# Expert and combine stage: a starting increment on the recycling semaphores, with their wait values shifted to match

A Trainium2 kernel in raw Bass, reviewed for correctness before it was run.

## The reference

~~~python
import numpy as np
import jax
import jax.numpy as jnp
def _softmax(x, axis=-1):
    return jax.nn.softmax(x, axis=axis)
def _gelu(x):
    return jax.nn.gelu(x, approximate=True)
def _silu(x):
    return jax.nn.silu(x)
def _sigmoid(x):
    return jax.nn.sigmoid(x)
def _layernorm(x, axis=-1, eps=1e-05):
    m = jnp.mean(x, axis=axis, keepdims=True)
    v = jnp.var(x, axis=axis, keepdims=True)
    return (x - m) / jnp.sqrt(v + eps)
def _scatter_add(tgt, idx, src, axis=0):
    return tgt.at[idx].add(src)
def _segment_sum(src, seg, n):
    return jax.ops.segment_sum(src, seg, n)
kernel_name = 'mk_decoder_preln_d1_seqx_r4_9b3c09'
def setup_inputs(seed: int=0):
    np.random.seed(seed)
    _w = jnp.asarray
    def _rec_inputs():
        import jax
        import jax.numpy as jnp
        _rk = jax.random.key(seed)
        x = -0.0005146 + 1 * jax.random.normal(jax.random.fold_in(_rk, 1), (8, 512, 256), jnp.float32)
        _lenS = 512 - jax.random.randint(jax.random.fold_in(_rk, 7), (8,), 0, max(1, 512 // 4) + 1, jnp.int32)
        _lenS2 = 1601 - jax.random.randint(jax.random.fold_in(_rk, 8), (8,), 0, max(1, 1601 // 4) + 1, jnp.int32)
        _ctx_768P = jax.random.normal(jax.random.fold_in(_rk, 11), (8, 16, 192), jnp.float32)
        _ctx_768c = jax.random.dirichlet(jax.random.fold_in(_rk, 511), 0.3 * jnp.ones((16,), jnp.float32), (8, 1601))
        _ctx_768t = jnp.einsum('bsk,bkd->bsd', _ctx_768c, _ctx_768P)
        _ctx_768t = _ctx_768t * jax.lax.rsqrt(jnp.mean(jnp.square(_ctx_768t)) + 1e-12) * 0.953939
        ctx_768 = -0.00040386 + 0.999972 * (_ctx_768t + 0.3 * jax.random.normal(jax.random.fold_in(_rk, 611), (8, 1601, 192), jnp.float32))
        _validS = jnp.arange(512)[None, :] < _lenS[:, None]
        _validS2 = jnp.arange(1601)[None, :] < _lenS2[:, None]
        _causal = jnp.tril(jnp.ones((512, 512), dtype=bool))
        mask_BxS2_bk0 = jnp.logical_not(jnp.broadcast_to(_validS2[:, :], (8, 1601)))
        return (x, ctx_768, mask_BxS2_bk0)
    x, ctx_768, mask_BxS2_bk0 = _rec_inputs()
    def _L0_attn_setup():
        import jax, jax.numpy as jnp
        import numpy as np
        B, S, D = (4, 512, 256)
        H = 16
        HS = D // H
        SCALE = HS ** 0.5
        key = jax.random.key(seed)
        ks = jax.random.split(key, 9)
        std = 1.0 / np.sqrt(D)
        def lin(kw, kb, fan_in, fan_out):
            w = jax.random.uniform(kw, (fan_in, fan_out), minval=-std, maxval=std, dtype=jnp.float32)
            b = jax.random.uniform(kb, (fan_out,), minval=-std, maxval=std, dtype=jnp.float32)
            return (w, b)
        Wq, bq = lin(ks[0], ks[1], D, D)
        Wk, bk = lin(ks[2], ks[3], D, D)
        Wv, bv = lin(ks[4], ks[5], D, D)
        Wm, bm = lin(ks[6], ks[7], D, D)
        x = jax.random.normal(ks[8], (B, S, D), dtype=jnp.float32)
        return {'x': x, 'Wq': Wq, 'bq': bq, 'Wk': Wk, 'bk': bk, 'Wv': Wv, 'bv': bv, 'Wm': Wm, 'bm': bm}
    _L0_attn_all = _L0_attn_setup()
    _L0_attn_in = {k: v for k, v in _L0_attn_all.items() if k in ('Wq', 'bq', 'Wk', 'bk', 'Wv', 'bv', 'Wm', 'bm')}
    del _L0_attn_all
    def _L0_xattn_setup():
        import jax, jax.numpy as jnp
        import numpy as np
        DIM_IN, DIM_LAT, DIM_HEAD = (192, 256, 64)
        INNER = max(DIM_LAT, DIM_IN)
        HEADS = INNER // DIM_HEAD
        SCALE = DIM_HEAD ** (-0.5)
        RMS_EPS = 1e-08
        LN_EPS = 1e-05
        def layernorm(x, g, b):
            mu = jnp.mean(x, axis=-1, keepdims=True)
            var = jnp.mean((x - mu) ** 2, axis=-1, keepdims=True)
            return (x - mu) * jax.lax.rsqrt(var + LN_EPS) * g + b
        def rmsnorm(x, gamma):
            norm = jnp.sqrt(jnp.sum(x * x, axis=-1, keepdims=True)) * x.shape[-1] ** (-0.5)
            return x / jnp.maximum(norm, RMS_EPS) * gamma
        key = jax.random.key(seed)
        ks = jax.random.split(key, 12)
        b, n, m = (4, 1024, 128)
        x = jax.random.normal(ks[0], (b, n, DIM_IN), jnp.float32)
        latents = jax.random.normal(ks[1], (b, m, DIM_LAT), jnp.float32)
        mask = jax.random.randint(ks[2], (b, n), 0, 2).astype(bool)
        s = lambda k, sh, fan: jax.random.normal(k, sh, jnp.float32) * fan ** (-0.5)
        return {'x': x, 'latents': latents, 'mask': mask, 'ln_x_g': jnp.ones((DIM_IN,), jnp.float32), 'ln_x_b': jnp.zeros((DIM_IN,), jnp.float32), 'ln_l_g': jnp.ones((DIM_LAT,), jnp.float32), 'ln_l_b': jnp.zeros((DIM_LAT,), jnp.float32), 'qn_g': jnp.ones((DIM_HEAD,), jnp.float32), 'kn_g': jnp.ones((DIM_HEAD,), jnp.float32), 'Wq': s(ks[3], (INNER, DIM_LAT), DIM_LAT), 'Wkv': s(ks[4], (2 * INNER, DIM_IN), DIM_IN), 'Wlkv': s(ks[5], (2 * INNER, DIM_LAT), DIM_LAT), 'Wo': s(ks[6], (DIM_LAT, INNER), INNER), 'bo': jnp.zeros((DIM_LAT,), jnp.float32)}
    _L0_xattn_all = _L0_xattn_setup()
    _L0_xattn_in = {k: v for k, v in _L0_xattn_all.items() if k in ('ln_x_g', 'ln_x_b', 'ln_l_g', 'ln_l_b', 'qn_g', 'kn_g', 'Wq', 'Wkv', 'Wlkv', 'Wo', 'bo')}
    del _L0_xattn_all
    def _L0_ffn_setup():
        import jax, jax.numpy as jnp
        import numpy as np
        B, S, D, H, E, K = (4, 512, 256, 1024, 8, 2)
        CAPACITY_FACTOR = 1.5
        C = int(CAPACITY_FACTOR * B * S * K / E)
        key = jax.random.key(seed)
        ks = jax.random.split(key, 6)
        x = jax.random.normal(ks[0], (B, S, D), dtype=jnp.float32)
        w_router = jax.random.normal(ks[1], (D, E), dtype=jnp.float32) * 0.02
        w1 = jax.random.normal(ks[2], (E, D, H), dtype=jnp.float32) * 0.02
        b1 = jnp.zeros((E, H), dtype=jnp.float32)
        w2 = jax.random.normal(ks[3], (E, H, D), dtype=jnp.float32) * 0.02
        b2 = jnp.zeros((E, D), dtype=jnp.float32)
        return {'x': x, 'w_router': w_router, 'w1': w1, 'b1': b1, 'w2': w2, 'b2': b2}
    _L0_ffn_all = _L0_ffn_setup()
    _L0_ffn_in = {k: v for k, v in _L0_ffn_all.items() if k in ('w_router', 'w1', 'b1', 'w2', 'b2')}
    del _L0_ffn_all
    return {'x': x, 'ctx_768': ctx_768, 'mask_BxS2_bk0': mask_BxS2_bk0, 'L0_attn_Wq': _L0_attn_in['Wq'], 'L0_attn_bq': _L0_attn_in['bq'], 'L0_attn_Wk': _L0_attn_in['Wk'], 'L0_attn_bk': _L0_attn_in['bk'], 'L0_attn_Wv': _L0_attn_in['Wv'], 'L0_attn_bv': _L0_attn_in['bv'], 'L0_attn_Wm': _L0_attn_in['Wm'], 'L0_attn_bm': _L0_attn_in['bm'], 'L0_xattn_ln_x_g': _L0_xattn_in['ln_x_g'], 'L0_xattn_ln_x_b': _L0_xattn_in['ln_x_b'], 'L0_xattn_ln_l_g': _L0_xattn_in['ln_l_g'], 'L0_xattn_ln_l_b': _L0_xattn_in['ln_l_b'], 'L0_xattn_qn_g': _L0_xattn_in['qn_g'], 'L0_xattn_kn_g': _L0_xattn_in['kn_g'], 'L0_xattn_Wq': _L0_xattn_in['Wq'], 'L0_xattn_Wkv': _L0_xattn_in['Wkv'], 'L0_xattn_Wlkv': _L0_xattn_in['Wlkv'], 'L0_xattn_Wo': _L0_xattn_in['Wo'], 'L0_xattn_bo': _L0_xattn_in['bo'], 'L0_ffn_w_router': _L0_ffn_in['w_router'], 'L0_ffn_w1': _L0_ffn_in['w1'], 'L0_ffn_b1': _L0_ffn_in['b1'], 'L0_ffn_w2': _L0_ffn_in['w2'], 'L0_ffn_b2': _L0_ffn_in['b2']}
def reference(x, ctx_768, mask_BxS2_bk0, L0_attn_Wq, L0_attn_bq, L0_attn_Wk, L0_attn_bk, L0_attn_Wv, L0_attn_bv, L0_attn_Wm, L0_attn_bm, L0_xattn_ln_x_g, L0_xattn_ln_x_b, L0_xattn_ln_l_g, L0_xattn_ln_l_b, L0_xattn_qn_g, L0_xattn_kn_g, L0_xattn_Wq, L0_xattn_Wkv, L0_xattn_Wlkv, L0_xattn_Wo, L0_xattn_bo, L0_ffn_w_router, L0_ffn_w1, L0_ffn_b1, L0_ffn_w2, L0_ffn_b2):
    import jax
    import jax.numpy as jnp
    def _L0_attn_ref(x, Wq, bq, Wk, bk, Wv, bv, Wm, bm):
        import jax, jax.numpy as jnp
        import numpy as np
        B, S, D = (4, 512, 256)
        H = 16
        HS = D // H
        SCALE = HS ** 0.5
        bs, seq, _ = x.shape
        def heads(w, b):
            return (x @ w + b).reshape(bs, seq, H, HS).transpose(0, 2, 1, 3)
        q = heads(Wq, bq)
        k = heads(Wk, bk)
        v = heads(Wv, bv)
        scores = jnp.einsum('bhqd,bhkd->bhqk', q, k) / SCALE
        causal_mask = jnp.arange(seq)[None, :] > jnp.arange(seq)[:, None]
        scores = jnp.where(causal_mask, jnp.float32(-1000000000000.0), scores)
        probs = jax.nn.softmax(scores, axis=-1)
        attn = jnp.einsum('bhqk,bhkd->bhqd', probs, v)
        attn = attn.transpose(0, 2, 1, 3).reshape(bs, seq, H * HS)
        return attn @ Wm + bm
    def _L0_xattn_ref(x, latents, mask, ln_x_g, ln_x_b, ln_l_g, ln_l_b, qn_g, kn_g, Wq, Wkv, Wlkv, Wo, bo):
        import jax, jax.numpy as jnp
        import numpy as np
        DIM_IN, DIM_LAT, DIM_HEAD = (192, 256, 64)
        INNER = max(DIM_LAT, DIM_IN)
        HEADS = INNER // DIM_HEAD
        SCALE = DIM_HEAD ** (-0.5)
        RMS_EPS = 1e-08
        LN_EPS = 1e-05
        def layernorm(x, g, b):
            mu = jnp.mean(x, axis=-1, keepdims=True)
            var = jnp.mean((x - mu) ** 2, axis=-1, keepdims=True)
            return (x - mu) * jax.lax.rsqrt(var + LN_EPS) * g + b
        def rmsnorm(x, gamma):
            norm = jnp.sqrt(jnp.sum(x * x, axis=-1, keepdims=True)) * x.shape[-1] ** (-0.5)
            return x / jnp.maximum(norm, RMS_EPS) * gamma
        b, n, _ = x.shape
        m = latents.shape[1]
        xn = layernorm(x, ln_x_g, ln_x_b)
        ln = layernorm(latents, ln_l_g, ln_l_b)
        q = ln @ Wq.T
        kv = jnp.concatenate([xn @ Wkv.T, ln @ Wlkv.T], axis=1)
        k, v = (kv[..., :INNER], kv[..., INNER:])
        split_heads = lambda t: t.reshape(t.shape[0], t.shape[1], HEADS, DIM_HEAD).transpose(0, 2, 1, 3)
        q, k, v = (split_heads(q), split_heads(k), split_heads(v))
        qn = rmsnorm(q, qn_g) * SCALE
        kn = rmsnorm(k, kn_g)
        attn = jnp.einsum('bhid,bhjd->bhij', qn, kn)
        full_mask = jnp.pad(mask, ((0, 0), (0, m)), constant_values=True)
        attn = jnp.where(full_mask[:, None, None, :], attn, -jnp.finfo(attn.dtype).max)
        attn = jax.nn.softmax(attn, axis=-1)
        out = jnp.einsum('bhij,bhjd->bhid', attn, v)
        out = out.transpose(0, 2, 1, 3).reshape(b, m, INNER)
        return out @ Wo.T + bo
    def _L0_ffn_ref(x, w_router, w1, b1, w2, b2):
        import jax, jax.numpy as jnp
        import numpy as np
        B, S, D, H, E, K = (4, 512, 256, 1024, 8, 2)
        CAPACITY_FACTOR = 1.5
        C = int(CAPACITY_FACTOR * B * S * K / E)
        Bs, Ss, Ds = x.shape
        N = Bs * Ss
        xf = x.reshape(N, Ds)
        logits = xf @ w_router
        probs = jax.nn.softmax(logits, axis=-1)
        gate, eidx = jax.lax.top_k(probs, K)
        gate = gate / jnp.sum(gate, axis=-1, keepdims=True)
        oh = jax.nn.one_hot(eidx, E, dtype=jnp.float32)
        ohf = oh.reshape(N * K, E)
        pos = jnp.cumsum(ohf, axis=0) - 1.0
        posk = jnp.sum(pos * ohf, axis=-1).reshape(N, K).astype(jnp.int32)
        keep = posk < C
        gate = gate * keep.astype(gate.dtype)
        e_flat = eidx.reshape(-1)
        p_flat = jnp.where(keep, posk, 0).reshape(-1)
        contrib = (xf[:, None, :] * keep[..., None].astype(xf.dtype)).reshape(N * K, Ds)
        expert_in = jnp.zeros((E, C, Ds), dtype=xf.dtype).at[e_flat, p_flat].add(contrib)
        h = jax.nn.relu(jnp.einsum('ecd,edh->ech', expert_in, w1) + b1[:, None, :])
        expert_out = jnp.einsum('ech,eho->eco', h, w2) + b2[:, None, :]
        tok = expert_out[e_flat, p_flat].reshape(N, K, -1)
        y = jnp.sum(tok * gate[..., None], axis=1)
        return y.reshape(Bs, Ss, -1)
    x = x + _L0_attn_ref(_layernorm(x, axis=-1), L0_attn_Wq, L0_attn_bq, L0_attn_Wk, L0_attn_bk, L0_attn_Wv, L0_attn_bv, L0_attn_Wm, L0_attn_bm)
    x = x + _L0_xattn_ref(ctx_768, _layernorm(x, axis=-1), mask_BxS2_bk0, L0_xattn_ln_x_g, L0_xattn_ln_x_b, L0_xattn_ln_l_g, L0_xattn_ln_l_b, L0_xattn_qn_g, L0_xattn_kn_g, L0_xattn_Wq, L0_xattn_Wkv, L0_xattn_Wlkv, L0_xattn_Wo, L0_xattn_bo)
    x = x + _L0_ffn_ref(_layernorm(x, axis=-1), L0_ffn_w_router, L0_ffn_w1, L0_ffn_b1, L0_ffn_w2, L0_ffn_b2)
    return x
_drawn_inputs = setup_inputs
def setup_inputs(seed=0):
    import zlib
    import numpy as np
    out = dict(_drawn_inputs(seed))
    spreads = {'L0_xattn_ln_x_g': (1.0, 0.2),
     'L0_xattn_ln_x_b': (0.0, 0.1),
     'L0_xattn_ln_l_g': (1.0, 0.2),
     'L0_xattn_ln_l_b': (0.0, 0.1),
     'L0_xattn_qn_g': (1.0, 0.588),
     'L0_xattn_kn_g': (1.0, 0.561),
     'L0_xattn_bo': (0.0, 0.1),
     'L0_ffn_b1': (0.0, 0.297),
     'L0_ffn_b2': (0.0, 0.1)}
    factors = {'L0_attn_Wq': 3.331, 'L0_attn_bq': 8.0, 'L0_attn_Wk': 3.295, 'L0_attn_bk': 8.0}
    for name, (base, spread) in spreads.items():
        noise = np.random.default_rng([zlib.crc32(name.encode()), seed]).standard_normal(out[name].shape)
        drawn = base * np.exp(spread * noise) if base else spread * noise
        out[name] = jnp.asarray(drawn.astype(out[name].dtype))
    for name, factor in factors.items():
        out[name] = (out[name] * factor).astype(out[name].dtype)
    return out
~~~

## The kernel before

This version passed the check below.

Parts that the change does not touch are left out, as marked.

~~~python
from contextlib import ExitStack
import concourse.bass as bass
from concourse import mybir
ALU = mybir.AluOpType
ACT = mybir.ActivationFunctionType
F32 = mybir.dt.float32
BF16 = mybir.dt.bfloat16
U32 = mybir.dt.uint32
U8 = mybir.dt.uint8
AX = mybir.AxisListType
ds = bass.ds
P = 128
B, S, D = 8, 512, 256
C = D // P
T = S // P
H, HS = 16, 16
SC, DC = 1601, 192
CT = -(-SC // P)
SCP = CT * P
KT = CT + T
XH, XD = 4, 64
E, HID, CAP = 8, 1024, 768
ST = CAP // P
HC = HID // P
EPS, RMS_EPS = 1e-5, 1e-8
NEG = -1e30
HEADROOM = 70.0
FAR = 1.0e6
Q_PARTS = [0, 0, 0, 1, 1, 2]
K_PARTS = [0, 1, 2, 0, 1, 0]
NPART = len(Q_PARTS)
MAXROW = NPART * HS
MADE = 32
DVE_STEPS = 58
POOL_STEPS = 7
class Count:
    def __init__(self, sem, per, before=0):
        self.sem, self.per, self.before = sem, per, before
    def at(self, turn, k):
        return turn * self.per + (self.before + k)
def decoder(nc, a, out):
    with ExitStack() as ctx:
        dram = lambda n, s, d: nc.dram_tensor(n, s, d, kind="Internal").ap()
# ... lines 44 to 50 left out
        kept = {n: ctx.enter_context(nc.sbuf_tensor(n, s, d)) for n, s, d in (
# ... lines 52 to 54 left out
def attention_and_routing(nc, a, kept, scratch):
    with ExitStack() as ctx:
        sb = lambda n, s, d=F32: ctx.enter_context(nc.sbuf_tensor(n, s, d))
        sem = lambda n: ctx.enter_context(nc.semaphore(n))
# ... lines 59 to 110 left out
        NPR = 10
# ... lines 112 to 126 left out
        psum = ctx.enter_context(nc.psum_tensor("psum", [P, 8, 512], F32))
        NG, NO, NS = 2, 2, 4
        G = lambda i: psum[:, i % NG, :]
        O = lambda i: psum[:, NG + i % NO, :]
        SX = lambda i: psum[:, NG + NO + i % NS, :]
        TOOK, NGU = {}, 0
# ... lines 133 to 139 left out
        NSU = H // 2 * 5 + XH * KT
        NOU = H // 4 + XH
# ... lines 142 to 144 left out
        C_ = lambda n, per, before=0: Count(sem(n), per, before)
        g_ready, g_taken = C_("product_ready", NGU), C_("product_taken", NGU)
        s_ready, s_done = C_("scores_ready", NSU), C_("exps_done", NSU)
        pr_used = C_("probs_used", H // 2 + XH * KT)
# ... lines 149 to 156 left out
        split = C_("parts_made", 6)
        stored = C_("parts_stored", 6 * 16)
        stacked = C_("parts_stacked", 2 * NPART * 16)
        xb_biased = C_("bias_added", 2)
# ... lines 161 to 172 left out
        LOADS = []
# ... lines 174 to 179 left out
        LOADS.append((router[:], a["L0_ffn_w_router"].rearrange("(c p) n -> p c n", p=P)))
        for i, n in enumerate(("g", "b")):
            LOADS.append((ln_l[:, :, i], a["L0_xattn_ln_l_" + n].rearrange("(c p) -> p c", p=P)))
            v = a["L0_xattn_ln_x_" + n].rearrange("(p a) -> p a", a=1)
            LOADS.append((ln_x[:, 0, i:i + 1], v[0:P, :]))
            LOADS.append((ln_x[0:DC - P, 1, i:i + 1], v[P:DC, :]))
        for i, n in enumerate(("qn_g", "kn_g")):
            v = a["L0_xattn_" + n]
            LOADS.append((grow[:, i, :], v.partition_broadcast(P)))
# ... lines 189 to 195 left out
        TURNED = [("Wq", 2, D, xwqT), ("Wo", 2, D, xwoT), ("Wlkv", 4, D, xwlT), ("Wkv", 4, DC, xwcT)]
        chunks = lambda w: [(k, min(P, w - k * P)) for k in range(-(-w // P))]
        @block.sync
        def _(sp):
            sp.wait_ge(sems["constants_made"], 4)
            for dst, src in LOADS:
                sp.dma_start(dst, src, allow_slow_non_contiguous=True).then_inc(sems["weights_loaded"], 16)
            for i, (n, t, w, _) in enumerate(TURNED):
                if i:
                    sp.wait_ge(sems["weight_turned"], C * i)
# ... lines 206 to 211 left out
            with sp.Fori(0, B) as b:
# ... lines 213 to 219 left out
                for i in range(2):
                    for j in range(3):
                        sp.wait_ge(split.sem, split.at(b, 3 * i + j + 1))
                        sp.dma_start(scratch["parts"][i, j, :, :].rearrange("(c p) s -> p c s", p=P),
                                     part[i][:, j, :, :]).then_inc(stored.sem, 16)
                sp.wait_ge(stored.sem, stored.at(b, 6 * 16))
                for i, order in enumerate((Q_PARTS, K_PARTS)):
                    for j, p in enumerate(order):
                        sp.dma_start(stack[i][j * HS:(j + 1) * HS, :, :],
                                     scratch["parts"][i, p, :, :].rearrange("(h d) s -> d h s", d=HS)
# ... lines 230 to 238 left out
        @block.gpsimd
        def _(pool):
            made = sems["constants_made"]
            nc.gpsimd.memset(mask8[:], 0).then_inc(made, 1)
# ... lines 243 to 247 left out
            zero_in = [(ident, ALU.not_equal, 1.0, 0.0, -1), (identb, ALU.not_equal, 1.0, 0.0, -1),
                       (hide_kq, ALU.is_ge, NEG, 0.0, 1), (hide_qk, ALU.is_ge, NEG, 0.0, -1),
                       (before, ALU.is_gt, 0.0, 1.0, 1)]
            for m, _, _, base, _ in zero_in:
                nc.gpsimd.memset(m[:], base).then_inc(made, 1)
# ... lines 253 to 260 left out
            for e in range(E):
                nc.gpsimd.memset(rank[:, :, e], float(E - e)).then_inc(made, 1)
            pool.wait_ge(made, 19 + E)
            for m, op, fill, _, sign in zero_in:
                nc.gpsimd.affine_select(out=m[:], in_=m[:], compare_op=op, fill=fill, base=0,
                                        pattern=[[sign, P]], channel_multiplier=-sign).then_inc(made, 1)
            pool.wait_ge(made, MADE)
            pool.wait_ge(sems["slots_cleared"], 16 * (E * CAP // (P * T)))
            nc.gpsimd.memset(tick[:, 0:1], 0.0).then_inc(turn_done.sem, 1)
            with pool.Fori(0, B) as b:
                n = [0]
                def step(ins):
                    n[0] += 1
                    ins.then_inc(p_step.sem, 1)
                    pool.wait_ge(p_step.sem, p_step.at(b, n[0]))
                def power(dst, src):
                    w = src.shape[1]
                    nc.gpsimd.tensor_tensor(dst, src, minus_half[:, 0:w], ALU.pow).then_inc(powered.sem, 1)
                ticks = [0]
                def held():
                    ticks[0] += 1
                    nc.gpsimd.tensor_tensor(tick[:, ticks[0]:ticks[0] + 1], ones[0:1, 0:1], ones[0:1, 0:1], ALU.add)
                pool.wait_ge(turn_done.sem, turn_done.at(b, 0))
                pool.wait_ge(padded.sem, padded.at(b, 1))
                power(inv[:, 0:T], var[:, 0:T])
                pool.wait_ge(padded.sem, padded.at(b, 2))
                power(inv[:, 0:CT], var[:, 0:CT])
                nc.gpsimd.tensor_copy(key_bias[:, 0:CT], ctx_bias[:, ds(b * CT, CT)]).then_inc(kb_ready.sem, 1)
                pool.wait_ge(normed.sem, normed.at(b, 1))
                for t in range(T):
                    add = nc.gpsimd.tensor_tensor(xb[:, t, :], xb[:, t, :], spread["bm"][:], ALU.add)
                add.then_inc(xb_biased.sem, 1)
                for i in range(2):
                    pool.wait_ge(g_taken.sem, g_taken.at(b, (TOOK["q"], TOOK["k"])[i]))
                    if i:
                        pool.wait_ge(split.sem, split.at(b, 3))
                    held()
                    nc.gpsimd.tensor_copy(part[i][:, 0], qk[i][:]).then_inc(split.sem, 1)
                    pool.wait_ge(split.sem, split.at(b, 3 * i + 1))
                    step(nc.gpsimd.tensor_tensor(rest, qk[i][:], part[i][:, 0], ALU.subtract))
                    held()
                    nc.gpsimd.tensor_copy(part[i][:, 1], rest).then_inc(split.sem, 1)
                    pool.wait_ge(split.sem, split.at(b, 3 * i + 2))
                    nc.gpsimd.tensor_tensor(part[i][:, 2], rest, part[i][:, 1], ALU.subtract
                                            ).then_inc(split.sem, 1)
                pool.wait_ge(padded.sem, padded.at(b, 3))
                step(nc.gpsimd.tensor_tensor(inv[:, 0:T], var[:, 0:T], minus_half[:, 0:T], ALU.pow))
                step(nc.gpsimd.tensor_tensor(inv2[:], inv[:, 0:T], inv[:, 0:T], ALU.mult))
# ... lines 309 to 312 left out
                nc.gpsimd.tensor_tensor(inv[:, 0:T], inv[:, 0:T], inv2[:], ALU.mult).then_inc(powered.sem, 1)
                pool.wait_ge(normed.sem, normed.at(b, 2))
                for t in range(T):
                    add = nc.gpsimd.tensor_tensor(xb[:, t, :], xb[:, t, :], spread["bo"][:], ALU.add)
                add.then_inc(xb_biased.sem, 1)
                pool.wait_ge(padded.sem, padded.at(b, 4))
                power(q_inv[:], q_ss[:])
                for k in range(C):
                    pool.wait_ge(g_taken.sem, g_taken.at(b, TOOK["latent_k"] - 1 + k))
                    if k:
                        pool.wait_ge(sq_used.sem, sq_used.at(b, k))
                    nc.gpsimd.tensor_tensor(xk2, xk[:, k, :], xk[:, k, :], ALU.mult).then_inc(sq_ready.sem, 1)
                pool.wait_ge(g_taken.sem, g_taken.at(b, TOOK["k_squares"]))
                power(k_inv[:], k_ss[:])
                pool.wait_ge(padded.sem, padded.at(b, 5))
                power(inv[:, 0:T], var[:, 0:T])
                pool.wait_ge(slots_ready.sem, slots_ready.at(b, 2))
                held()
                for t in range(T):
                    for k in range(2):
                        nc.gpsimd.indirect_dma_start(
                            scratch["expert_in"], bass.IndirectOffsetOnAxis(slot[k][:, t:t + 1], 0), xn[:, t, :],
                            None, bounds_check=E * CAP - 1, oob_is_err=False).then_inc(scattered.sem, 16)
                pool.wait_ge(scattered.sem, scattered.at(b, 2 * T * 16))
                pool.wait_ge(x2_out.sem, x2_out.at(b, 16))
                held()
                nc.gpsimd.memset(tick[:, 0:1], 0.0).then_inc(turn_done.sem, 1)
                assert n[0] == p_step.per, n
        @block.scalar
        def _(act):
            with act.Fori(0, B) as b:
                act.wait_ge(turn_done.sem, turn_done.at(b, 0))
                for pair in range(H // 2):
                    if pair >= 2:
                        act.wait_ge(pr_used.sem, pr_used.at(b, pair - 1))
                    for u in range(5):
                        i = 5 * pair + u
                        act.wait_ge(s_ready.sem, s_ready.at(b, i + 1))
                        nc.scalar.activation(pr[:, i % NPR, :], SX(i), ACT.Exp).then_inc(s_done.sem, 1)
                act.wait_ge(kb_ready.sem, kb_ready.at(b, 1))
                act.wait_ge(powered.sem, powered.at(b, 5))
                for h in range(XH):
                    for j in range(KT):
                        i = H // 2 * 5 + h * KT + j
                        act.wait_ge(s_ready.sem, s_ready.at(b, i + 1))
                        m = h * KT + j - NPR
                        act.wait_ge(pr_used.sem, pr_used.at(b, H // 2 + max(m + 1, 0)))
                        bias = key_bias[:, j:j + 1] if j < CT else shift[:, 0:1]
                        nc.scalar.activation(pr[:, i % NPR, :], SX(i), ACT.Exp, bias=bias,
                                             scale=k_inv[:, j * XH + h:j * XH + h + 1]).then_inc(s_done.sem, 1)
                act.wait_ge(g_taken.sem, g_taken.at(b, TOOK["logits"]))
                nc.scalar.activation(r["ex"][:], r["lg"][:], ACT.Exp).then_inc(ex_ready.sem, 1)
        @block.tensor
        def _(pe):
            mm, turn = nc.tensor.matmul, nc.tensor.transpose
            pe.wait_ge(sems["constants_made"], MADE)
            k = 0
            for i, (_, t, w, dst) in enumerate(TURNED):
                pe.wait_ge(sems["raw_loaded"], 16 * (i + 1))
                for ch, cw in chunks(w):
# ... lines 373 to 383 left out
            with pe.Fori(0, B) as b:
# ... lines 385 to 395 left out
                def turned(src, tiles, width=D):
                    for ch, cw in chunks(width):
                        for t0 in range(0, tiles, 4):
                            dst = bank()
                            for t in range(t0, min(t0 + 4, tiles)):
                                last = turn(dst[0:cw, (t - t0) * P:(t - t0 + 1) * P],
                                            src[:, t, ch * P:ch * P + cw], ident[:])
                            last.then_inc(g_ready.sem, 1)
                def to_features(w, col, src, width, n, contract=D):
                    for t0 in range(0, n, 512):
                        dst = bank()
                        tw = min(512, n - t0)
                        for ch, cw in chunks(contract):
                            last = mm(dst[:, 0:tw], w[0:cw, ch, col:col + width], src[0:cw, ch, t0:t0 + tw],
                                      start=ch == 0, stop=ch == C - 1)
                        last.then_inc(g_ready.sem, 1)
                def to_tokens(w, col, src, tiles, contract=D):
                    for t0 in range(0, tiles, 2):
                        dst = bank()
                        for t in range(t0, min(t0 + 2, tiles)):
                            for ch, cw in chunks(contract):
                                last = mm(dst[:, (t - t0) * D:(t - t0 + 1) * D], src[0:cw, ch, t * P:(t + 1) * P],
                                          w[0:cw, ch, col:col + D], start=ch == 0, stop=ch == C - 1)
                        last.then_inc(g_ready.sem, 1)
                pe.wait_ge(normed.sem, normed.at(b, 1))
                turned(xn, T)
# ... lines 422 to 438 left out
                for h in range(0, H, 2):
                    for hh in (h, h + 1):
                        seen(bank(), hh, 3).then_inc(g_ready.sem, 1)
                        dst = bank()
                        seen(dst, hh, 2)
                        seen(dst[:, 3 * P:], hh, 0).then_inc(g_ready.sem, 1)
                    dst = bank()
                    seen(dst, h, 1)
                    seen(dst[:, 2 * P:], h + 1, 1).then_inc(g_ready.sem, 1)
                dst = bank()
                pe.wait_ge(g_taken.sem, g_taken.at(b, g[0] - 1))
                turn(dst[:, 0:P], nmax_pad[:], ident[:]).then_inc(g_ready.sem, 1)
                def scored(dst, h, k):
                    w = S - k * P
# ... lines 453 to 500 left out
                for ch in range(C):
# ... lines 502 to 504 left out
                    for t in range(T):
                        last = turn(dst[:, t * P:(t + 1) * P], at[:, t, ch * P:(ch + 1) * P], ident[:])
                    last.then_inc(g_ready.sem, 1)
                dst = bank()
                for ch in range(C):
                    pe.wait_ge(sq_ready.sem, sq_ready.at(b, ch + 1))
                    for j in range(KT):
                        last = mm(dst[:, j * XH + 2 * ch:j * XH + 2 * ch + 2], xk2[:, j * P:(j + 1) * P], halves[:],
                                  start=True, stop=True)
                    last.then_inc(sq_used.sem if ch < C - 1 else g_ready.sem, 1)
                pe.wait_ge(g_taken.sem, g_taken.at(b, g[0] - 1))
                def xscores(h, j):
# ... lines 517 to 520 left out
                for u in range(3):
                    xscores(*units[u])
                for u, (h, j) in enumerate(units):
                    if u + 3 < len(units):
                        xscores(*units[u + 3])
# ... lines 526 to 542 left out
                for t in range(T):
                    for ch in range(C):
                        last = mm(dst[:, t * E:(t + 1) * E], xnT[:, ch, t * P:(t + 1) * P], router[:, ch, :],
                                  start=ch == 0, stop=ch == C - 1)
                last.then_inc(g_ready.sem, 1)
                pe.wait_ge(hot_ready.sem, hot_ready.at(b, 1))
                dst = bank()
                for t in range(T + 1):
                    for u in range(min(t + 1, T)):
                        last = mm(dst[:, t * E:(t + 1) * E], before[:] if u == t else ones[:], r["m"][:, u, :],
                                  start=u == 0, stop=u == min(t, T - 1))
                last.then_inc(g_ready.sem, 1)
                assert (g[0], s[0], o[0]) == (NGU, NSU, NOU), (g, s, o)
        @block.vector
        def _(dve):
            V = nc.vector
# ... lines 559 to 585 left out
            with dve.Fori(0, B) as b:
                g, o, n = [0], [0], [0]
                def took():
                    g[0] += 1
                    dve.wait_ge(g_ready.sem, g_ready.at(b, g[0]))
                    return G(g[0] - 1)
                def step(ins):
# ... lines 593 to 629 left out
                copied(xnT)
                for i, (n_, scale) in enumerate((("bq", HS ** -0.5), ("bk", 1.0))):
                    for oc in range(C):
                        V.tensor_scalar(qk[i][:, oc, :], took(), b_self[n_][:, oc:oc + 1], scale,
# ... lines 634 to 720 left out
                lg = took()[:, 0:T * E].rearrange("p (t e) -> p t e", t=T)
                wide = lambda x: x[:].unsqueeze(2).to_broadcast([P, T, E])
                step(V.tensor_reduce(c["mx"][:], lg, AX.X, ALU.max))
                V.tensor_tensor(r["lg"][:], lg, wide(c["mx"]), ALU.subtract).then_inc(g_taken.sem, 1)
# ... lines 725 to 735 left out
                        step(V.scalar_tensor_tensor(out=r["pr"][:], in0=r["oh0"][:], scalar=-2.0, in1=r["pr"][:],
                                                    op0=ALU.mult, op1=ALU.add))
                V.tensor_tensor(r["m"][:], r["oh0"][:], r["oh1"][:], ALU.add).then_inc(hot_ready.sem, 1)
                src = took()
                step(V.tensor_tensor(r["pos"][:], src[:, 0:T * E].rearrange("p (t e) -> p t e", t=T),
                                     carry[:].unsqueeze(1).to_broadcast([P, T, E]), ALU.add))
                V.tensor_tensor(carry[:], src[:, T * E:(T + 1) * E], carry[:], ALU.add).then_inc(g_taken.sem, 1)
                dve.wait_ge(g_taken.sem, g_taken.at(b, g[0]))
                step(V.tensor_tensor(c["sm"][:], c["m0"][:], c["m1"][:], ALU.add))
                step(V.reciprocal(c["rc"][:], c["sm"][:]))
                for k in range(2):
                    p_, k_, b_, f_ = (c[f"{x}{k}"] for x in "pkbf")
                    step(V.tensor_tensor(r["t"][:], r["pos"][:], r[f"oh{k}"][:], ALU.mult))
                    step(V.tensor_reduce(p_[:], r["t"][:], AX.X, ALU.add))
                    step(V.tensor_scalar(k_[:], p_[:], float(CAP), None, ALU.is_lt))
                    step(V.tensor_scalar(b_[:], c[f"r{k}"][:], -float(CAP), float(E * CAP), ALU.mult, ALU.add))
                    step(V.tensor_tensor(p_[:], p_[:], k_[:], ALU.mult))
                    step(V.tensor_tensor(p_[:], p_[:], b_[:], ALU.add))
                    step(V.tensor_copy(kept["gather_at"][:, ds(b, 1), k, :], p_[:].unsqueeze(1)))
                    step(V.tensor_scalar(f_[:], k_[:], -FAR, FAR, ALU.mult, ALU.add))
                    step(V.tensor_tensor(f_[:], f_[:], p_[:], ALU.add))
                    step(V.tensor_copy(slot[k][:], f_[:]))
                    step(V.tensor_tensor(f_[:], c[f"m{k}"][:], c["rc"][:], ALU.mult))
                    V.tensor_tensor(kept["gates"][:, ds(b, 1), k, :], f_[:].unsqueeze(1), k_[:].unsqueeze(1),
                                    ALU.mult).then_inc(slots_ready.sem, 1)
                    dve.wait_ge(slots_ready.sem, slots_ready.at(b, k + 1))
                assert (g[0], o[0], n[0]) == (NGU, NOU, v_step.per), (g, o, n)
def experts_and_combine(nc, a, kept, scratch, out):
    with ExitStack() as ctx:
        sb = lambda n, s, d=F32: ctx.enter_context(nc.sbuf_tensor(n, s, d))
        sem = lambda n: ctx.enter_context(nc.semaphore(n))
        ident = kept["ident"]
        HALF = CAP // 2
        w1 = [sb(f"w1_{i}", [P, C, HID]) for i in range(2)]
        w2 = [sb(f"w2_{i}", [P, HC, D]) for i in range(2)]
        b1 = [sb(f"b1_{i}", [P, HC]) for i in range(2)]
        b1_rows = sb("b1_rows", [E * HC, P])
        b1T = sb("b1T", [P, E * HC])
        b2 = [sb(f"b2_{i}", [P, D]) for i in range(2)]
        xe = [sb(f"xe_{i}", [P, ST, D]) for i in range(2)]
        xeT = [sb(f"xeT_{i}", [P, C, CAP]) for i in range(2)]
        hT = [sb(f"hT_{i}", [P, HC, CAP]) for i in range(2)]
        oe = [sb(f"oe_{i}", [P, ST, D]) for i in range(2)]
        rows_at = [sb(f"rows_at_{i}", [P, 2, T], U32) for i in range(2)]
        gate = [sb(f"gate_{i}", [P, 2, T]) for i in range(2)]
        tick = sb("tick2", [1, 2])
        y = [sb(f"y_{i}", [P, 2, T, D]) for i in range(2)]
        res = [sb(f"res_{i}", [P, T, D]) for i in range(2)]
        psum = ctx.enter_context(nc.psum_tensor("psum2", [P, 8, 512], F32))
        NR = 4
        G = lambda i: psum[:, i % NR, :]
        A = lambda i: psum[:, NR + i % NR, :]
        GX, GO, GA = 2 * C, ST // 2, HC * 2
        C_ = lambda n, per: Count(sem(n), per)
        loaded = [C_(f"weights_in_{i}", 4 * 16) for i in range(2)]
        g_ready, g_taken = C_("ffn_product_ready", 2 * (GX + GO)), C_("ffn_product_taken", 2 * (GX + GO))
        h_ready, h_done = C_("hidden_ready", 2 * GA), C_("hidden_done", 2 * GA)
        stored = [C_(f"expert_rows_stored_{i}", 16) for i in range(2)]
        copied_ = C_("indices_copied", 2 * 2)
        gathered = [C_(f"rows_gathered_{i}", 2 * T * 16) for i in range(2)]
        res_in = [C_(f"residual_in_{i}", 16) for i in range(2)]
        half_added = C_("first_rows_added", 2 * 2)
        out_done = [C_(f"output_stored_{i}", 16) for i in range(2)]
        b1_in, b1_turned, b1_kept = sem("b1_loaded"), sem("b1_turned"), sem("b1_kept")
        b1_here = C_("b1_copied", 2)
        block = ctx.enter_context(nc.Block())
        @block.sync
        def _(sp):
            sp.dma_start(b1_rows[:], a["L0_ffn_b1"].rearrange("e (c p) -> (e c) p", p=P)).then_inc(b1_in, 16)
            with sp.Fori(0, E // 2) as i:
                for j in range(2):
                    e = 2 * i + j
                    sp.wait_ge(stored[j].sem, stored[j].at(i, 0))
                    row = lambda x: x[ds(e, 1), :]
                    sp.dma_start(xe[j][:], scratch["expert_in"][ds(e * CAP, CAP), :]
                                 .rearrange("(t p) d -> p t d", p=P)).then_inc(loaded[j].sem, 16)
                    sp.dma_start(w1[j][:], a["L0_ffn_w1"][ds(e, 1), :, :].rearrange("a (c p) n -> p (a c) n", p=P)
                                 ).then_inc(loaded[j].sem, 16)
                    sp.dma_start(w2[j][:], a["L0_ffn_w2"][ds(e, 1), :, :].rearrange("a (c p) n -> p (a c) n", p=P)
                                 ).then_inc(loaded[j].sem, 16)
                    sp.dma_start(b2[j][:], row(a["L0_ffn_b2"]).rearrange("a n -> (a n)").partition_broadcast(P)
                                 ).then_inc(loaded[j].sem, 16)
            with sp.Fori(0, B // 2) as i:
                for j in range(2):
                    sp.wait_ge(out_done[j].sem, out_done[j].at(i, 0))
                    sp.dma_start(res[j][:], scratch["resid"][ds(2 * i + j, 1), :, :]
                                 .rearrange("a (t p) d -> p (a t) d", p=P)).then_inc(res_in[j].sem, 16)
        @block.scalar
        def _(act):
            act.wait_ge(b1_turned, 1)
            nc.scalar.activation(b1T[:], A(0)[:, 0:E * HC], ACT.Copy).then_inc(b1_kept, 1)
            act.wait_ge(b1_kept, 1)
            with act.Fori(0, E // 2) as i:
                n = 0
                for j in range(2):
                    nc.scalar.activation(b1[j][:], b1T[:, ds((2 * i + j) * HC, HC)], ACT.Copy).then_inc(b1_here.sem, 1)
                    act.wait_ge(b1_here.sem, b1_here.at(i, j + 1))
                    act.wait_ge(loaded[j].sem, loaded[j].at(i, 4 * 16))
                    for hc in range(HC):
                        for half in range(2):
                            act.wait_ge(h_ready.sem, h_ready.at(i, n + 1))
                            nc.scalar.activation(hT[j][:, hc, half * HALF:(half + 1) * HALF], A(n)[:, 0:HALF],
                                                 ACT.Relu, bias=b1[j][:, hc:hc + 1]).then_inc(h_done.sem, 1)
                            n += 1
                    act.wait_ge(g_taken.sem, g_taken.at(i, (j + 1) * (GX + GO)))
                    act.dma_start(scratch["expert_out"][ds((2 * i + j) * CAP, CAP), :]
                                  .rearrange("(t p) d -> p t d", p=P), oe[j][:]).then_inc(stored[j].sem, 16)
            for j in range(2):
                act.wait_ge(stored[j].sem, 16 * (E // 2))
            with act.Fori(0, B // 2) as i:
                for j in range(2):
                    act.wait_ge(half_added.sem, half_added.at(i, 2 * j + 2))
                    act.dma_start(out[ds(2 * i + j, 1), :, :].rearrange("a (t p) d -> p (a t) d", p=P), res[j][:]
                                  ).then_inc(out_done[j].sem, 16)
            for j in range(2):
                act.wait_ge(out_done[j].sem, 16 * (B // 2))
        @block.tensor
        def _(pe):
            mm = nc.tensor.matmul
            pe.wait_ge(b1_in, 16)
            nc.tensor.transpose(A(0)[:, 0:E * HC], b1_rows[:], ident[0:E * HC, 0:E * HC]).then_inc(b1_turned, 1)
            pe.wait_ge(b1_kept, 1)
            with pe.Fori(0, E // 2) as i:
                g, n = [0], 0
                def bank():
                    g[0] += 1
                    if g[0] > NR:
                        pe.wait_ge(g_taken.sem, g_taken.at(i, g[0] - NR))
                    else:
                        pe.wait_ge(g_taken.sem, g_taken.at(i, 0))
                    return G(g[0] - 1)
                for j in range(2):
                    pe.wait_ge(loaded[j].sem, loaded[j].at(i, 4 * 16))
                    for ch in range(C):
                        for half in range(2):
                            dst = bank()
                            for t in range(ST // 2):
                                last = nc.tensor.transpose(dst[:, t * P:(t + 1) * P],
                                                           xe[j][:, half * (ST // 2) + t, ch * P:(ch + 1) * P], ident[:])
                            last.then_inc(g_ready.sem, 1)
                    pe.wait_ge(g_taken.sem, g_taken.at(i, g[0]))
                    for hc in range(HC):
                        for half in range(2):
                            pe.wait_ge(h_done.sem, h_done.at(i, max(n + 1 - NR, 0)))
                            for ch in range(C):
                                last = mm(A(n)[:, 0:HALF], w1[j][:, ch, hc * P:(hc + 1) * P],
                                          xeT[j][:, ch, half * HALF:(half + 1) * HALF], start=ch == 0, stop=ch == C - 1)
                            last.then_inc(h_ready.sem, 1)
                            n += 1
                    for t in range(ST):
                        if t % 2 == 0:
                            dst = bank()
                        if t == 0:
                            pe.wait_ge(h_done.sem, h_done.at(i, n))
                        for hc in range(HC):
                            last = mm(dst[:, t % 2 * D:(t % 2 + 1) * D], hT[j][:, hc, t * P:(t + 1) * P], w2[j][:, hc, :],
                                      start=hc == 0, stop=hc == HC - 1)
                        if t % 2:
                            last.then_inc(g_ready.sem, 1)
        @block.vector
        def _(dve):
            V = nc.vector
            with dve.Fori(0, E // 2) as i:
                g = [0]
                def took():
                    g[0] += 1
                    dve.wait_ge(g_ready.sem, g_ready.at(i, g[0]))
                    return G(g[0] - 1)
                for j in range(2):
                    for ch in range(C):
                        for half in range(2):
                            V.tensor_copy(xeT[j][:, ch, half * HALF:(half + 1) * HALF], took()[:, 0:HALF]
                                          ).then_inc(g_taken.sem, 1)
                    dve.wait_ge(loaded[j].sem, loaded[j].at(i, 4 * 16))
                    dve.wait_ge(stored[j].sem, stored[j].at(i, 0))
                    for t in range(0, ST, 2):
                        V.tensor_tensor(oe[j][:, t:t + 2, :], took().rearrange("p (t d) -> p t d", t=2),
                                        b2[j][:].unsqueeze(1).to_broadcast([P, 2, D]), ALU.add).then_inc(g_taken.sem, 1)
            with dve.Fori(0, B // 2) as i:
                for j in range(2):
                    dve.wait_ge(gathered[j].sem, gathered[j].at(i, 2 * T * 16))
                    dve.wait_ge(res_in[j].sem, res_in[j].at(i, 16))
                    dve.wait_ge(copied_.sem, copied_.at(i, 2 * j + 2))
                    for k in range(2):
                        for t in range(T):
                            last = V.scalar_tensor_tensor(out=res[j][:, t, :], in0=y[j][:, k, t, :],
                                                          scalar=gate[j][:, k, t:t + 1], in1=res[j][:, t, :],
                                                          op0=ALU.mult, op1=ALU.add)
                        last.then_inc(half_added.sem, 1)
                        dve.wait_ge(half_added.sem, half_added.at(i, 2 * j + k + 1))
        @block.gpsimd
        def _(pool):
            for j in range(2):
                pool.wait_ge(stored[j].sem, 16 * (E // 2))
            with pool.Fori(0, B // 2) as i:
                for j in range(2):
                    pool.wait_ge(half_added.sem, half_added.at(i, 0))
                    nc.gpsimd.tensor_copy(rows_at[j][:].unsqueeze(1), kept["gather_at"][:, ds(2 * i + j, 1), :, :]
                                          ).then_inc(copied_.sem, 1)
                    nc.gpsimd.tensor_copy(gate[j][:].unsqueeze(1), kept["gates"][:, ds(2 * i + j, 1), :, :]
                                          ).then_inc(copied_.sem, 1)
                    pool.wait_ge(copied_.sem, copied_.at(i, 2 * j + 2))
                    nc.gpsimd.tensor_tensor(tick[:, j:j + 1], ident[0:1, 0:1], ident[0:1, 0:1], ALU.add)
                    for k in range(2):
                        for t in range(T):
                            nc.gpsimd.indirect_dma_start(
                                y[j][:, k, t, :], None, scratch["expert_out"],
                                bass.IndirectOffsetOnAxis(rows_at[j][:, k, t:t + 1], 0),
                                bounds_check=E * CAP - 1, oob_is_err=False).then_inc(gathered[j].sem, 16)
_INS = ["x", "ctx_768", "mask_BxS2_bk0", "L0_attn_Wq", "L0_attn_bq", "L0_attn_Wk", "L0_attn_bk", "L0_attn_Wv",
        "L0_attn_bv", "L0_attn_Wm", "L0_attn_bm", "L0_xattn_ln_x_g", "L0_xattn_ln_x_b", "L0_xattn_ln_l_g",
        "L0_xattn_ln_l_b", "L0_xattn_qn_g", "L0_xattn_kn_g", "L0_xattn_Wq", "L0_xattn_Wkv", "L0_xattn_Wlkv",
        "L0_xattn_Wo", "L0_xattn_bo", "L0_ffn_w_router", "L0_ffn_w1", "L0_ffn_b1", "L0_ffn_w2", "L0_ffn_b2"]
def kernel(**inputs):
    import numpy as _np
    import concourse.bacc as _bacc
    from concourse import mybir as _mybir
    from concourse.bass_utils import run_bass_kernel_spmd as _run
    nc = _bacc.Bacc("TRN2", target_bir_lowering=False, num_devices=1)
    arrays, a = {}, {}
    for name in _INS:
        x = _np.ascontiguousarray(inputs[name])
        arrays[f"in_{name}"] = x
        a[name] = nc.dram_tensor(f"in_{name}", x.shape, _mybir.dt.from_np(x.dtype), kind="ExternalInput").ap()
    out = nc.dram_tensor("out", (B, S, D), F32, kind="ExternalOutput").ap()
    decoder(nc, a, out)
    r = _run(nc, [arrays], core_ids=[0])
    return r.results[0]["out"]
~~~

## The change

The second stage recycles its PSUM banks and double-buffered SBUF tiles through semaphores whose first-trip waits used to be for zero. This version gives seven of those semaphores a starting count of one, posted by GpSimd memsets into spare columns of `tick`, and builds that one into every wait through the `before` field of `Count`. The first trip then waits on a real increment just as later trips do, following the scheme the first stage already uses for `turn_done`. The semaphore `half_added` is also renamed `added`.

~~~diff
--- before.py
+++ after.py
@@ -777,26 +777,26 @@
         hT = [sb(f"hT_{i}", [P, HC, CAP]) for i in range(2)]
         oe = [sb(f"oe_{i}", [P, ST, D]) for i in range(2)]
         rows_at = [sb(f"rows_at_{i}", [P, 2, T], U32) for i in range(2)]
         gate = [sb(f"gate_{i}", [P, 2, T]) for i in range(2)]
-        tick = sb("tick2", [1, 2])
+        tick = sb("tick2", [1, 9])
         y = [sb(f"y_{i}", [P, 2, T, D]) for i in range(2)]
         res = [sb(f"res_{i}", [P, T, D]) for i in range(2)]
         psum = ctx.enter_context(nc.psum_tensor("psum2", [P, 8, 512], F32))
         NR = 4
         G = lambda i: psum[:, i % NR, :]
         A = lambda i: psum[:, NR + i % NR, :]
         GX, GO, GA = 2 * C, ST // 2, HC * 2
-        C_ = lambda n, per: Count(sem(n), per)
+        C_ = lambda n, per, before=0: Count(sem(n), per, before)
         loaded = [C_(f"weights_in_{i}", 4 * 16) for i in range(2)]
-        g_ready, g_taken = C_("ffn_product_ready", 2 * (GX + GO)), C_("ffn_product_taken", 2 * (GX + GO))
-        h_ready, h_done = C_("hidden_ready", 2 * GA), C_("hidden_done", 2 * GA)
-        stored = [C_(f"expert_rows_stored_{i}", 16) for i in range(2)]
+        g_ready, g_taken = C_("ffn_product_ready", 2 * (GX + GO)), C_("ffn_product_taken", 2 * (GX + GO), 1)
+        h_ready, h_done = C_("hidden_ready", 2 * GA), C_("hidden_done", 2 * GA, 1)
+        stored = [C_(f"expert_rows_stored_{i}", 16, 1) for i in range(2)]
         copied_ = C_("indices_copied", 2 * 2)
         gathered = [C_(f"rows_gathered_{i}", 2 * T * 16) for i in range(2)]
         res_in = [C_(f"residual_in_{i}", 16) for i in range(2)]
-        half_added = C_("first_rows_added", 2 * 2)
-        out_done = [C_(f"output_stored_{i}", 16) for i in range(2)]
+        added = C_("rows_added", 2 * 2, 1)
+        out_done = [C_(f"output_stored_{i}", 16, 1) for i in range(2)]
         b1_in, b1_turned, b1_kept = sem("b1_loaded"), sem("b1_turned"), sem("b1_kept")
         b1_here = C_("b1_copied", 2)
         block = ctx.enter_context(nc.Block())
         @block.sync
@@ -840,16 +840,16 @@
                     act.wait_ge(g_taken.sem, g_taken.at(i, (j + 1) * (GX + GO)))
                     act.dma_start(scratch["expert_out"][ds((2 * i + j) * CAP, CAP), :]
                                   .rearrange("(t p) d -> p t d", p=P), oe[j][:]).then_inc(stored[j].sem, 16)
             for j in range(2):
-                act.wait_ge(stored[j].sem, 16 * (E // 2))
+                act.wait_ge(stored[j].sem, stored[j].at(E // 2, 0))
             with act.Fori(0, B // 2) as i:
                 for j in range(2):
-                    act.wait_ge(half_added.sem, half_added.at(i, 2 * j + 2))
+                    act.wait_ge(added.sem, added.at(i, 2 * j + 2))
                     act.dma_start(out[ds(2 * i + j, 1), :, :].rearrange("a (t p) d -> p (a t) d", p=P), res[j][:]
                                   ).then_inc(out_done[j].sem, 16)
             for j in range(2):
-                act.wait_ge(out_done[j].sem, 16 * (B // 2))
+                act.wait_ge(out_done[j].sem, out_done[j].at(B // 2, 0))
         @block.tensor
         def _(pe):
             mm = nc.tensor.matmul
             pe.wait_ge(b1_in, 16)
@@ -920,17 +920,19 @@
                         for t in range(T):
                             last = V.scalar_tensor_tensor(out=res[j][:, t, :], in0=y[j][:, k, t, :],
                                                           scalar=gate[j][:, k, t:t + 1], in1=res[j][:, t, :],
                                                           op0=ALU.mult, op1=ALU.add)
-                        last.then_inc(half_added.sem, 1)
-                        dve.wait_ge(half_added.sem, half_added.at(i, 2 * j + k + 1))
+                        last.then_inc(added.sem, 1)
+                        dve.wait_ge(added.sem, added.at(i, 2 * j + k + 1))
         @block.gpsimd
         def _(pool):
+            for i, x in enumerate((g_taken, h_done, *stored, added, *out_done)):
+                nc.gpsimd.memset(tick[:, 2 + i:3 + i], 0.0).then_inc(x.sem, 1)
             for j in range(2):
-                pool.wait_ge(stored[j].sem, 16 * (E // 2))
+                pool.wait_ge(stored[j].sem, stored[j].at(E // 2, 0))
             with pool.Fori(0, B // 2) as i:
                 for j in range(2):
-                    pool.wait_ge(half_added.sem, half_added.at(i, 0))
+                    pool.wait_ge(added.sem, added.at(i, 0))
                     nc.gpsimd.tensor_copy(rows_at[j][:].unsqueeze(1), kept["gather_at"][:, ds(2 * i + j, 1), :, :]
                                           ).then_inc(copied_.sem, 1)
                     nc.gpsimd.tensor_copy(gate[j][:].unsqueeze(1), kept["gates"][:, ds(2 * i + j, 1), :, :]
                                           ).then_inc(copied_.sem, 1)
~~~

## The check

The check is the build for the chip, then a run in the instruction-level simulator with its race detector on. The run must end, and the outputs must be finite and agree with the reference within bounds. The ways it can end:

A. it passes
B. a data race: two accesses to the same memory (SBUF, PSUM or DRAM) that nothing orders, a PSUM bank conflict among them
C. a semaphore race: a wait that different increments can meet, or an increment or clear that is not ordered with a wait and can change what the wait sees
D. deadlock or hang: instructions wait on each other for ever, whether the build finds the cycle, the simulator stops, or the run times out
E. NaN or inf turns up in an output or on the way
F. wrong values: finite, but they differ from the reference by more than the check allows
G. a read of memory that was never written or still holds another tile's data, or an access out of bounds
H. the build refuses the kernel: no space, an operand or instruction that the hardware rules do not allow, or a check of the builder such as low-precision accumulation
I. the chip stops the program with an error

## The review, before the run

**Which counters moved.** `before=1` is given to `g_taken`, `h_done`, `stored[0..1]`, `added` and `out_done[0..1]`, which is seven semaphores. The pool loop covers `(g_taken, h_done, *stored, added, *out_done)`, also seven, with one increment each. It writes columns 2 to 8 of `tick`, now `[1, 9]`, so the last slice `8:9` fits. Columns 0 and 1 remain for the ordering op in the combine loop, so no column has two users.

**Literal waits.** The old raw values `16 * (E // 2)` and `16 * (B // 2)` become `.at(E // 2, 0)` and `.at(B // 2, 0)`, which is 4*16+1 = 65. Increments are 1 + 4*16 = 65, so these waits are exact. A leftover wait for 64 could have passed before the last DMA had fully landed, but none remains. All other waits on the seven go through `.at`. No use of `half_added` is left in this function.

**Who can increment first.** This is the main risk, because each semaphore now has two sources.
- `g_taken` (14 per trip): PE's first `bank()` waits for 1. DVE increments only after `g_ready`, which PE posts after that wait. The memset therefore comes first, and DVE's counts run 2 to 15 in trip 0. Trip 1 starts at 15 = 14+1.
- `h_done` (32 per trip): PE waits for `at(0, 0)` = 1 before the first hidden matmul, and ACT increments only after `h_ready`. The waits for n = 1..3 are also for 1, which the memset alone has already met.
- `stored[j]`: SP waits for 1 before loading, and DVE waits for 1 before writing `oe[j]`. ACT's store follows `g_taken.at(i, (j + 1) * (GX + GO))`, hence both waits. No partial DMA count can stand in for the memset. A trip-1 wait of 17 needs the memset and all 16.
- `added` (4 per trip): pool waits for 1 itself before the index copies and gathers. DVE waits on `copied_` and `gathered`, so its first increment follows the memset. ACT waits for 3 and 5 in trip 0, matching two and four DVE increments plus one.
- `out_done[j]`: SP waits for 1, then loads `res[j]`. DVE needs `res_in`, and ACT stores after `added`, so the DMA increment is later.

**Deadlock.** The memsets are pool's first instructions in the block and wait on nothing. Pool's long waits for `stored` come after all seven, so every other engine is released. Placed after those waits, they would have closed a cycle.

**Buffer reuse.** `w1`, `w2`, `xe`, `oe`, `hT`, `res` and the PSUM banks are guarded by the same events as before; both sides moved by one. The early memset writes SBUF that stage one may have used. SP's first DMA into `b1_rows` already relied on the same block boundary in the version that passed.

**Space and operands.** `tick` grows from 8 to 36 bytes on a stage total of roughly 143 KiB per partition, below the limit. A one-element GpSimd memset with an increment already appears in stage one. The memsets read nothing, and `tick` feeds no output.

**Numerics.** No arithmetic, layout or dtype changed.

**Least trust.** `stored` and `out_done` now mix a compute increment of 1 with DMA increments of 16. The Trainium skill's page "DMA: Bandwidth & Descriptors" advises a dedicated DMA semaphore that is zero at first use and waits at multiples of 16. Here the values are 1, 17, 33, 49 and 65. Each is an exact boundary, with the memset ordered before any DMA on that semaphore. A checker that enforced the advice literally, or refused two kinds of source, would object; nothing in the code shows one doing so.

Chances: A 0.81, B 0.03, C 0.08, D 0.02, E 0.005, F 0.01, G 0.01, H 0.03, I 0.005.

Forecast: A

## The result

The version passed the check.

## Which parts matter

Each of these was run through the same check:

- the change without its part at lines 851 to 851 (from `act.wait_ge(out_done[j].sem, 16 * (B // 2))`) of the kernel before: failed with a semaphore race ("SemaphoreRace: Activation (I-4065) waits for semaphore $153 output_stored_0 >= 64, which can be met part-way through Activation (I-4051) (incremented it to 65): on hardware the wait may pass before all of it has landed.")

## Why

The change holds because seven semaphores start one higher and every wait on them moved up by one, and because each memset is ordered before the first increment from the other source. The version passed, so the check found neither a semaphore race nor a wait that cannot be met. The previous version, with first-trip waits for zero, also passed. The starting increment was therefore not needed for this check.

**The literal waits.** A wait written through `.at` picks up `before` by itself; a raw number does not. ACT's last wait became `out_done[j].at(B // 2, 0)`, which is 4*16+1 = 65. The increments on each `out_done[j]` are one memset and four stores of 16, also 65.

The run with `16 * (B // 2)` put back decides this point. It failed with "waits for semaphore $153 output_stored_0 >= 64, which can be met part-way through Activation (I-4051) (incremented it to 65)". After three stores the count is 49. The fourth store can bring it to 64 when 15 of its 16 increments have arrived. The wait would pass with part of `res[0]` possibly not yet in `out`, although nothing else in the kernel is wrong.

The two other raw waits, on `stored[j]` in ACT and in pool, were shifted in the same way. By the same sum, an unshifted 64 in pool's wait could let the gathers start before the last expert's rows had all landed. That was not run.

**Memset before the other source.**
- `g_taken`: PE's first `bank()` waits for 1, and DVE increments only after `g_ready`.
- `h_done`: PE waits for 1 before the first hidden matmul, and ACT increments only after `h_ready`.
- `stored[j]`: SP waits for 1 before its loads, and DVE waits for 1 before writing `oe[j]`. ACT's store follows DVE through `g_taken`.
- `added`: pool waits for 1 before the index copies and gathers that DVE needs.
- `out_done[j]`: SP waits for 1 before loading `res[j]`, which DVE and then ACT's store depend on.

So no wait for 1 can be met by a stray part of a DMA, and later waits (17, 33, 49, 65) need the memset and whole transfers.

**Base and increment must agree.** With the memset but without `before` on `g_taken`, PE's wait for `g_taken.at(i, g[0])` after the first four transposed banks would be for 4. The memset and three DVE copies would meet that, so PE could read a part of `xeT[0]` that DVE had not written. With `before` but no memset, PE would wait for a 1 that DVE cannot post first. Neither was run.

**Position of the loop.** The memsets come first in pool's body, before `pool.wait_ge(stored[j].sem, stored[j].at(E // 2, 0))`. Placed after that wait, pool would wait for stores that depend on PE and SP, which would be waiting for the memsets. This was not run.

**Storage.** `tick` has nine columns; the loop writes 2 to 8 and the combine loop uses 0 and 1.

**Not settled.** Only one part was removed. The other shifted waits, the `before` values and the width of `tick` rest on reading the code and on the pass.

## On a chip

The Trainium skill's page "DMA: Bandwidth & Descriptors" says a DMA semaphore must be 0 at first DMA use and be waited on at multiples of 16. `stored` and `out_done` start at 1 and are waited on at 17, 33, 49 and 65, which the simulator accepts; nothing shown tells whether a chip run would behave the same.

## The review in hindsight

The forecast was right. The deciding step was to compare the literal waits with the new totals: "Increments are 1 + 4*16 = 65, so these waits are exact. A leftover wait for 64 could have passed before the last DMA had fully landed, but none remains." The run with the old literal restored failed in just that way, on `output_stored_0`.

The second useful step was to ask, for each semaphore, which of its two sources can increment first, and to name the wait that puts the memset ahead. The review rightly put least trust in the semaphores that mix an increment of 1 with DMA increments of 16. The pass shows that the checker does not refuse the mixture on `stored` and `out_done`. No real flaw stands out.

## What to carry to other kernels

When a semaphore gains a starting increment, search for every wait on it that is written as a raw number, since waits built by a helper that adds the base shift by themselves and raw ones do not. A DMA wait that is one short of the full total is a race, because 15 of the last transfer's 16 increments can meet it; only the full count means the data has landed. Check the waits after the loops too: here the one after the last loop was enough to fail the kernel.
